# A change to a kernel

A Trainium2 kernel in raw Bass. Each change is traced through the code before it is run; then its result is given, and at the end why.

## The inputs

From the reference program:

~~~python
kernel_name = 'mk_early_fusion_d2_tok_img1024_r4_dbd7f9'
~~~

The reference program's inputs, by name, type and shape:

~~~text
x: float32 [16, 96, 96, 3]
txt: float32 [16, 77, 256]
L0_tok_W_proj: float32 [256, 768]
L0_tok_b_proj: float32 [256]
L0_tok_pos_emb: float32 [36, 256]
L0_attn_qkv_w: float32 [256, 768]
L0_attn_qkv_b: float32 [768]
L0_attn_out_w: float32 [256, 256]
L0_attn_out_b: float32 [256]
L0_ffn_up: float32 [8, 512, 256]
L0_ffn_gate: float32 [8, 512, 256]
L0_ffn_down: float32 [8, 256, 512]
L0_ffn_router: float32 [8, 256]
L0_ffn_w_up_s: float32 [512, 256]
L0_ffn_w_gate_s: float32 [512, 256]
L0_ffn_w_down_s: float32 [256, 512]
L1_attn_in_proj_w: float32 [512, 256]
L1_attn_in_proj_b: float32 [512]
L1_attn_conv_w: float32 [256, 1, 4]
L1_attn_conv_b: float32 [256]
L1_attn_x_proj_w: float32 [96, 256]
L1_attn_x_proj_b: float32 [96]
L1_attn_dt_proj_w: float32 [256, 64]
L1_attn_dt_proj_b: float32 [256]
L1_attn_A_log: float32 [1, 16]
L1_attn_D_param: float32 [256]
L1_attn_out_proj_w: float32 [256, 256]
L1_attn_out_proj_b: float32 [256]
L1_attn_skip_proj_w: float32 [256, 256]
L1_attn_skip_proj_b: float32 [256]
L1_ffn_clip_x: float32 [1]
L1_ffn_clip_down: float32 [1]
L1_ffn_w_gate: float32 [704, 256]
L1_ffn_w_up: float32 [704, 256]
L1_ffn_w_down: float32 [256, 704]
~~~

## The kernel

This version passes the check below. Parts that the changes do not touch are left out, as marked.

~~~python
from contextlib import ExitStack
import numpy as np
import concourse.bass as bass
from concourse import mybir
F32 = mybir.dt.float32
BF16 = mybir.dt.bfloat16
I32 = mybir.dt.int32
ALU = mybir.AluOpType
ACT = mybir.ActivationFunctionType
AX = mybir.AxisListType
P = 128
B, IMG, TXT, D = 16, 36, 77, 256
S = IMG + TXT
SROWS = S // 16 * 16
ATTN_LOADS = 9
T = B * S
KT = D // P
PATCH = 768
PK = PATCH // P
HEADS, HD = 16, 16
QUADS = HEADS // 4
HT8 = P // HD
EXPERTS, HID = 8, 512
HT = HID // P
EPS = 1e-5
LN_OPS, LN_VAR = 11, 7
CHOICE_OPS = 6
WORK = 9472
NEG = -1e30
UP, GATE, DOWN, EW = 0, KT * HID, 2 * KT * HID, 2 * KT * HID + HT * D
STATES, TAPS, RANK = 16, 4, 64
GB = 2
GROUPS = B // GB
N = GB * S
CHUNKS = STATES // 2
FFN, FT, FP = 704, 8, 88
# ... lines 37 to 47 stand in the diff
TAIL_SEQS = 4
EARLY_SEQS, LAST_SEQS = slice(0, B - GB), slice(B - GB, B)
FG = 4
ETILE = 128
ETILES = (T + EXPERTS * (ETILE - 1)) // ETILE
SLOTS = ETILES * ETILE
C_ID, C_MQ, C_MK, C_UP = 0, 128, 128 + S, 128 + 2 * S
C_REP = C_UP + S
C_E8 = C_REP + 32
C_K128 = C_E8 + EXPERTS
NK128 = (T + ETILE - 1) // ETILE
C_TILE = C_K128 + NK128
C_RES = C_TILE + ETILES
C_RES8 = C_RES + EXPERTS * B
NCONST = C_RES8 + EXPERTS
class Seq:
    def __init__(self, eng, sem, base=0):
        self.eng, self.sem, self.base, self.n = eng, sem, base, 0
    def done(self, instruction):
        instruction.then_inc(self.sem, 1)
        self.n += 1
    def wait(self):
        self.eng.wait_ge(self.sem, self.base + self.n)
    def step(self, instruction):
        self.done(instruction)
        self.wait()
def build(nc, a, out):
    ctx = ExitStack()
    with ctx:
        def sb(name, shape, dt=F32):
            return ctx.enter_context(nc.sbuf_tensor(name, shape, dt))
        def sem(name):
            return ctx.enter_context(nc.semaphore(name))
        ps = ctx.enter_context(nc.psum_tensor("ps", [P, 8, 512], F32))
        resid = sb("resid", [S, B, D])
        const = sb("const", [P, NCONST])
        identb = sb("identb", [P, P], BF16)
        mask_q = sb("mask_q", [S, S], BF16)
        mask_k = sb("mask_k", [S, S], BF16)
        ones2 = sb("ones2", [2, P])
        ones = ones2[0:1, :]
        onesf = sb("onesf", [P, P])
        round_at = sb("round_at", [P, 2])
        stats = sb("stats", [S, B, 6])
        lnt = sb("lnt", [S, 6, B])
        mean = sb("mean", [S, B])
        rstd = sb("rstd", [S, B])
        shift = sb("shift", [S, B])
        arena = sb("arena", [P, EXPERTS * EW])
        work = sb("work", [P, WORK])
        ident = const[:, C_ID:C_ID + P]
        def psb(bank):
            return ps[:, bank, :].bitcast(BF16)
        def decay_ps(n):
            return ps[:, 4 + n, 0:KT * N].rearrange("p (q s) -> p q s", s=S)
        def view(store, at, shape, parts=P):
            n = int(np.prod(shape))
            v = store[0:parts, at:at + n]
            if len(shape) > 1:
                names = "abcd"[:len(shape)]
                v = v.rearrange(f"p ({' '.join(names)}) -> p {' '.join(names)}", **{k: s for k, s in zip(names[1:], shape[1:])})
            return v
        class Place:
            def __init__(self, store, at=0):
                self.store, self.at = store, at
            def take(self, shape, parts=P):
                v = view(self.store, self.at, shape, parts)
                self.at += int(np.prod(shape))
                assert self.at <= self.store.shape[1], self.at
                return v
        pl = Place(arena)
        patches = pl.take((PK, B * IMG))
        tok_w = pl.take((PK, D))
        tok_bias = pl.take((KT,))
        pos = pl.take((KT, IMG))
        tokT = pl.take((KT, B * IMG))
        pl = Place(work)
        qk_w = pl.take((KT, 2 * KT, P))
        qk_b = pl.take((2 * KT,))
        v_w = pl.take((KT, D))
# ... lines 128 to 201 left out
        skip_w = pl.take((KT, D))
        outskip_b = pl.take((D,), 2)
# ... lines 204 to 209 left out
        xn3 = [pl.take((D,), S) for _ in range(GB)]
        x3T = [pl.take((KT, N)) for _ in range(2)]
        xpad = pl.take((KT, GB, TAPS - 1 + S))
# ... lines 213 to 283 left out
        xn3_ready, x3T_ps, x3T_ready, xin_ps, res_ps = sem("xn3_ready"), sem("x3T_ps"), sem("x3T_ready"), sem("xin_ps"), sem("res_ps")
# ... lines 285 to 308 left out
        def _(sp):
# ... lines 310 to 319 left out
            for dst, name in ((v_b, "v_b"), (o_b, "o_b")):
                sp.dma_start(dst[0:SROWS], a[name].broadcast_to([SROWS, D])).then_inc(attn_in, 16)
                sp.dma_start(dst[SROWS:S], a[name]).then_inc(attn_in, 16)
            for c, name in enumerate(("clip_x", "clip_h")):
                sp.dma_start(clips[:, c:c + 1], a[name].broadcast_to([P, 1])).then_inc(clip_in, 16)
# ... lines 325 to 327 left out
            sp.dma_start(slots_in.rearrange("(t p) d -> p t d", p=P),
                         zero.unsqueeze(1).broadcast_to([P, ETILES, D])).then_inc(slots_zeroed, 16)
# ... lines 330 to 345 left out
            for dst, name in ((in_w, "in_w"), (in_b, "in_b"), (conv_w, "conv_w"), (conv_b, "conv_b"), (rank_w, "rank_w"),
                              (rank_b, "rank_b"), (bc_w, "bc_w"), (bc_b, "bc_b"), (dt_w, "dt_w"), (dt_b, "dt_b"),
                              (d_par, "d_par"), (out_w, "out_w"), (skip_w, "skip_w"), (outskip_b, "outskip_b")):
                sp.dma_start(dst, a[name]).then_inc(ssm_in, 16)
            sp.dma_start(raw_d, a["f_down"]).then_inc(ffn_d_in, 16)
            sp.dma_start(a_neg, a["a_log"].broadcast_to([P, STATES])).then_inc(ssm_in, 16)
# ... lines 352 to 358 left out
            for g in range(GROUPS):
# ... lines 360 to 365 left out
                sp.dma_start(c_all[par], c_rows[par].unsqueeze(0).broadcast_to([P, STATES, N])).then_inc(c_in[par], 16)
# ... lines 367 to 371 left out
        def pool_attention(pool):
            def spread_keys(b):
                pool.wait_ge(qk_ready, b + 1)
                pool.tensor_tensor(kz, qkT[:, KT:2 * KT, :].unsqueeze(2).broadcast_to([P, KT, 2, S]),
                                   head_mask.unsqueeze(1).unsqueeze(3).broadcast_to([P, KT, 2, S]), ALU.mult).then_inc(kz_ready, 1)
            def spread_queries(b):
                pool.tensor_tensor(qz, qkT[:, 0:KT, :].unsqueeze(2).broadcast_to([P, KT, 2, S]),
                                   head_mask.unsqueeze(1).unsqueeze(3).broadcast_to([P, KT, 2, S]), ALU.mult).then_inc(qz_ready, 1)
# ... lines 380 to 401 left out
        def pool_ssm(pool):
# ... lines 403 to 410 left out
            def step(g, par, c_loads, more=True):
                for c in range(CHUNKS):
# ... lines 413 to 422 left out
                    pool.tensor_tensor(read[kp], state[kp], c_all[par][:, 2 * c:2 * c + 2, :].unsqueeze(2).broadcast_to([P, 2, KT, N]), ALU.mult)\
# ... lines 424 to 438 left out
        def _(pool):
# ... lines 440 to 443 left out
            pool.memset(ones2[:, :], 1.0).then_inc(pool_set, 1)
# ... lines 445 to 605 left out
        def act_ssm(act):
            def turn(g, par):
                act.wait_ge(x3T_ps, g + 1)
                act.activation(x3T[par], ps[:, 0, 0:KT * N].rearrange("p (k s) -> p k s", k=KT), ACT.Copy).then_inc(x3T_ready, 1)
            def normalise(g):
                for r in range(GB):
                    b = GB * g + r
                    act.activation(xn3[r], resid[:, b, :], ACT.Identity, bias=shift[:, bass.ds(b, 1)],
                                   scale=rstd[:, bass.ds(b, 1)]).then_inc(xn3_ready, 1)
            def pad(g):
                act.wait_ge(xin_ps, g + 1)
                for m in range(KT):
                    act.activation(xpad[:, m, :, TAPS - 1:], ps[:, 1, m * N:(m + 1) * N].rearrange("p (b s) -> p b s", b=GB),
# ... lines 619 to 648 left out
            def decays(g, c, par, first=False):
# ... lines 650 to 652 left out
                for n in range(2):
                    if not first:
                        act.wait_ge(state_ready, 2 * k + n + 1)
                    act.activation(decay_ps(n)[:, :, 1:], delta[par].rearrange("p k (b s) -> p (k b) s", b=GB)[:, :, 1:],
                                   ACT.Exp, scale=a_neg[:, 2 * c + n:2 * c + n + 1]).then_inc(decay_ready, 1)
            def step(g, par, more=True, before=True, turn_next=True):
                for c in range(CHUNKS):
# ... lines 660 to 665 left out
                    if more:
                        if c == AT_SILU:
                            silus(g + 1, 1 - par)
                        if c == AT_RANK_OUT:
                            projections(g + 1, 1 - par)
                        if c == AT_SOFTPLUS:
# ... lines 672 to 733 left out
        def dve_tokens(dve):
# ... lines 735 to 744 left out
            for m in range(KT):
                for c in range(2):
                    dve.wait_ge(tok_ps, 2 * m + c + 1)
                    h = B // 2 * IMG
                    dve.tensor_tensor(tokT[:, m, c * h:(c + 1) * h].rearrange("p (b n) -> p b n", n=IMG),
                                      ps[:, 2 * m + c, 0:h].rearrange("p (b n) -> p b n", n=IMG),
                                      pos[:, m, :].unsqueeze(1).broadcast_to([P, B // 2, IMG]), ALU.add).then_inc(tokT_ready, 1)
# ... lines 752 to 756 left out
        def dve_attention(dve):
# ... lines 758 to 761 left out
            def queries_keys(b):
                dve.wait_ge(qk_ps, b + 1)
                dve.tensor_tensor(qkT, ps[:, 1, 0:2 * KT * S].rearrange("p (t s) -> p t s", t=2 * KT),
                                  qk_b.unsqueeze(2).broadcast_to([P, 2 * KT, S]), ALU.add).then_inc(qk_ready, 1)
# ... lines 766 to 771 left out
            def maxima(b):
                for r in range(QUADS):
                    dve.wait_ge(score_ps, QUADS * b + r + 1)
                    dve.tensor_reduce(negmax[:, 0, 4 * r:4 * r + 4].unsqueeze(2), ps[0:S, 3 + r, 0:4 * S].rearrange("p (j s) -> p j s", j=4),
                                      AX.X, ALU.max, negate=True).then_inc(negmax_ready, 1)
                dve.wait_ge(negmax_ready, QUADS * b + QUADS)
                dve.tensor_copy(negmax[:, 1:3, 0:HEADS], negmax[:, 0, 0:HEADS].unsqueeze(1).broadcast_to([S, 2, HEADS])).then_inc(negmax3_ready, 1)
# ... lines 779 to 786 left out
            def weigh(b):
# ... lines 788 to 791 left out
                dve.tensor_tensor(attn_n.rearrange("p (h e) -> p h e", h=HEADS), heads[:, :, 0:HD],
                                  rsum.broadcast_to([S, HEADS, HD]), ALU.mult).then_inc(attn_ready, 1)
# ... lines 794 to 814 left out
            dve.tensor_copy(max_pick, const[0:96, C_REP:C_REP + HEADS].unsqueeze(2).broadcast_to([96, HEADS, P])).then_inc(pick_done, 1)
# ... lines 816 to 834 left out
        def dve_router(dve):
# ... lines 836 to 842 left out
            q.step(dve.tensor_tensor(rpick, logits, rtop.broadcast_to([S, B, EXPERTS]), ALU.is_equal))
            e8 = const[0:S, C_E8:C_E8 + EXPERTS].unsqueeze(1).broadcast_to([S, B, EXPERTS])
            q.step(dve.tensor_tensor(rpick, rpick, e8, ALU.mult))
            q.step(dve.tensor_reduce(rtop, rpick, AX.X, ALU.min))
            q.step(dve.tensor_tensor(chosen, rtop.broadcast_to([S, B, EXPERTS]), e8, ALU.is_equal))
            assert q.n == CHOICE_OPS
            dve.tensor_copy(chosenb[:, :, :], chosen).then_inc(chosen_ready, 1)
        def dve_slots(dve):
# ... lines 851 to 856 left out
            q.step(dve.tensor_tensor(etiles, summed[:, :, B - 1:B].broadcast_to([S, EXPERTS, NK128]),
                                     const[0:S, C_K128:C_K128 + NK128].unsqueeze(1).broadcast_to([S, EXPERTS, NK128]), ALU.is_gt))
# ... lines 859 to 862 left out
            q.step(dve.tensor_tensor(tile_ge, const[0:S, C_TILE:C_TILE + ETILES].unsqueeze(2).broadcast_to([S, ETILES, EXPERTS]),
                                     esum.unsqueeze(1).broadcast_to([S, ETILES, EXPERTS]), ALU.is_ge))
            q.step(dve.tensor_reduce(tile_e, tile_ge, AX.X, ALU.add))
            q.done(dve.tensor_scalar(tile_expert[:, :], tile_e[0:1, :], float(EXPERTS - 1), None, ALU.min))
            q.step(dve.scalar_tensor_tensor(out=summed, in0=ebase.unsqueeze(2).broadcast_to([S, EXPERTS, B]), scalar=float(ETILE),
# ... lines 868 to 1027 left out
        def dve_ssm_tables(dve):
# ... lines 1029 to 1035 left out
            dve.tensor_copy(pick, const[0:96, C_REP:C_REP + 32].unsqueeze(2).broadcast_to([96, 32, P])).then_inc(pick_done, 1)
        def dve_ssm(dve):
# ... lines 1038 to 1050 left out
            def normalise(g):
                for r in range(GB):
                    b = GB * g + r
# ... lines 1054 to 1061 left out
            def drives(g, c, par):
# ... lines 1063 to 1066 left out
                dve.tensor_tensor(drive[kp], dx[par].unsqueeze(1).broadcast_to([P, 2, KT, N]),
                                  ps[:, 2 + kp, 0:2 * N].rearrange("p (n s) -> p n s", n=2).unsqueeze(2).broadcast_to([P, 2, KT, N]),
# ... lines 1069 to 1081 left out
            def add_resid(g):
                dve.wait_ge(ssm_ps, g + 1)
                r = resid[:, bass.ds(GB * g, GB), :]
                dve.tensor_tensor(r, ps[0:S, 7, :].rearrange("p (b d) -> p b d", b=GB), r, ALU.add).then_inc(resid3_ready, 1)
                dve.wait_ge(resid3_ready, g + 1)
                for q in range(GB):
                    dve.bn_stats(stats[:, GB * g + q, :], resid[:, GB * g + q, :]).then_inc(stats_done, 1)
            def step(g, par, more=True, before=True, turn_next=True):
                for c in range(CHUNKS):
# ... lines 1091 to 1096 left out
                    if more and c == AT_STEPS:
# ... lines 1098 to 1159 left out
        def pe_attention(pe):
# ... lines 1161 to 1167 left out
            def queries_keys(b):
                pe.wait_ge(xT_ready, b + 1)
                for t in range(2 * KT):
                    for k in range(KT):
                        last = pe.matmul(ps[:, 1, t * S:(t + 1) * S], qk_w[:, k, t, :], xT[:, k, :],
                                         start=k == 0, stop=k == KT - 1, skip_group_check=True)
                last.then_inc(qk_ps, 1)
            def values(b):
                for k in range(KT):
                    last = pe.matmul(ps[0:S, 0, 0:D], xT[:, k, :], v_w[:, k, :], start=k == 0, stop=k == KT - 1, skip_group_check=True)
                last.then_inc(v_ps, 1)
            def scores(b):
                pe.wait_ge(kz_ready, b + 1)
                for t in range(KT):
                    for r in range(QUADS):
                        rows = slice(32 * r, 32 * r + 32)
                        pe.matmul(ps[0:S, 3 + r, 2 * t * S:2 * (t + 1) * S], qkT[rows, t, :], kz[rows, t, :, :],
                                  start=t == 0, stop=False, tile_position=(32 * r, 0), skip_group_check=True)
                for r in range(QUADS):
                    mask(r, mask_q, stop=True).then_inc(score_ps, 1)
            def scores_t(b):
                pe.wait_ge(qz_ready, b + 1)
                for half in range(2):
                    pe.wait_ge(negmax_ready, 4 * b + 2 * half + 2)
                    for t in range(KT):
                        for r in range(2 * half, 2 * half + 2):
                            rows = slice(32 * r, 32 * r + 32)
                            pe.matmul(ps[0:S, 3 + r, 2 * t * S:2 * (t + 1) * S], qkT[rows, KT + t, :], qz[rows, t, :, :],
                                      start=t == 0, stop=False, tile_position=(32 * r, 0), skip_group_check=True)
                for r in range(QUADS):
                    mask(r, mask_k, stop=False)
            def mask(r, m, stop):
                return pe.matmul(ps[0:S, 3 + r, 0:4 * S], identb[0:S, 0:S], m[:, :].unsqueeze(1).broadcast_to([S, 4, S]),
                                 start=False, stop=stop, skip_group_check=True)
# ... lines 1202 to 1204 left out
            def less_max(b):
                pe.wait_ge(nm_hi_ready, 2 * b + 2)
                pe.wait_ge(nm3_ready, 2 * b + 2)
                for r in range(QUADS):
                    for j in range(4):
                        last = pe.matmul(ps[0:S, 3 + r, j * S:(j + 1) * S], max_pick[:, 4 * r + j, 0:S], nm3, start=False, stop=True, skip_group_check=True)
                    last.then_inc(scoreT_ps, 1)
            def weighted(b):
                pe.wait_ge(v_ready, b + 1)
                for r in range(QUADS):
                    pe.wait_ge(probs_ready, QUADS * b + r + 1)
                    for j in range(4):
                        c = slice(32 * j, 32 * j + 32)
                        last = pe.matmul(ps[c, 7, r * S:(r + 1) * S], vh[:, 4 * r + j, :], probs[:, r, j, :],
                                         start=True, stop=True, tile_position=(0, 32 * j), skip_group_check=True)
# ... lines 1220 to 1276 left out
        def pe_score(pe, b):
            pe.wait_ge(xT2_ready, b + 1)
            for k in range(KT):
                last = pe.matmul(ps[0:S, 7, b * EXPERTS:(b + 1) * EXPERTS], xT2[:, k, b * S:(b + 1) * S], router_w[:, k, :],
                                 start=k == 0, stop=k == KT - 1, skip_group_check=True)
# ... lines 1282 to 1302 left out
        def pe_shared(pe):
            pe.wait_ge(xT2_ready, B)
            def group(g):
# ... lines 1306 to 1314 left out
                for pair in range(2):
                    pe.wait_ge(sresid_ready, 2 * g + pair + 1)
                    for r in range(2):
                        for m in range(HT):
                            b = 2 * pair + r
                            last = pe.matmul(ps[0:S, pair, r * D:(r + 1) * D], s_hT[:, m, b * S:(b + 1) * S],
                                             sh_w[:, DOWN + m * D:DOWN + (m + 1) * D], start=m == 0, stop=m == HT - 1,
                                             skip_group_check=True)
# ... lines 1323 to 1396 left out
        def pe_ffn(pe):
# ... lines 1398 to 1415 left out
                    pe.wait_ge((hid_even, fup_ready)[m % 2], g * (FT // 2) + m // 2 + 1)
                    for bank, w, done in ((2 * pair, gq, fgate_ps), (2 * pair + 1, uq, fup_ps)):
                        for k in range(KT):
                            last = pe.matmul(ps[0:FP, bank, 0:4 * S], w[:, k, m * FP:(m + 1) * FP], xqT[:, k, bass.ds(g * 4 * S, 4 * S)],
                                             start=k == 0, stop=k == KT - 1)
                        last.then_inc(done, 1)
            scales(1, FP)
            pe.wait_ge(dscale_ready, KT)
            for k in range(KT):
                last = pe.matmul(ps[:, 6, k * P:(k + 1) * P], onesf[:, :], diag_d[:, k, :], start=True, stop=True, skip_group_check=True)
            last.then_inc(dscaleT_ps, 1)
            for b in range(B):
                pe.wait_ge((hq_even, hq_odd)[b // 2 % 2], b // 4 + 1)
                if b >= 4:
                    pe.wait_ge(fy_ready, b - 3)
                for m in range(FT):
                    last = pe.matmul(ps[0:S, b % 4, 0:D], hq[:, m, b * S:(b + 1) * S], dq[:, m, :], start=m == 0, stop=m == FT - 1)
                last.then_inc(fdown_ps, 1)
        def pe_ssm(pe):
            def turn(g, first=False):
                pe.wait_ge(xn3_ready, GB * g + GB)
                if not first:
                    pe.wait_ge(proj_ready, 4 * g)
                for k in range(KT):
                    for r in range(GB):
                        last = pe.transpose(ps[:, 0, k * N + r * S:k * N + (r + 1) * S], xn3[r][:, k * P:(k + 1) * P], ident[0:S, 0:S])
                last.then_inc(x3T_ps, 1)
            def project_in(g, par, half, first=False):
                pe.wait_ge(x3T_ready, g + 1)
                if not first:
                    pe.wait_ge(softplus_ready, g)
                for m in range(half * KT, half * KT + KT):
                    for k in range(KT):
                        last = pe.matmul(ps[:, 1 - m // KT, m % KT * N:(m % KT + 1) * N], in_w[:, k, m * P:(m + 1) * P], x3T[par][:, k, :],
                                         start=k == 0, stop=k == KT - 1, skip_group_check=True)
                    if m % KT == KT - 1:
                        last.then_inc((xin_ps, res_ps)[m // KT], 1)
            def convolve(g):
                pe.wait_ge(xpad_ready, KT * g + KT)
                for m in range(KT):
                    for t in range(TAPS):
                        last = pe.matmul(ps[:, 1, m * N:(m + 1) * N], conv_diag[:, m, t, :], xpad[:, m, :, t:t + S],
                                         start=t == 0, stop=t == TAPS - 1, skip_group_check=True)
                last.then_inc(conv_ps, 1)
            def project_x(g, par):
                pe.wait_ge(xc_ready, KT * g + KT)
                pe.wait_ge(res_ready, KT * g + KT)
                for w, rows, at in ((rank_w, RANK, 0), (bc_w, 96, N)):
                    for k in range(KT):
                        last = pe.matmul(ps[0:rows, 0, at:at + N], w[:, k, :], xc[par][:, k, :], start=k == 0, stop=k == KT - 1,
                                         skip_group_check=True)
                last.then_inc(proj_ps, 1)
            def project_dt(g):
                pe.wait_ge(proj_ready, 4 * g + 1)
                for m in range(KT):
                    last = pe.matmul(ps[:, 1, m * N:(m + 1) * N], dt_w[:, m * P:(m + 1) * P], rankT, start=True, stop=True, skip_group_check=True)
                last.then_inc(dt_ps, 1)
            def spread(g, c, par):
                k, kp = g * CHUNKS + c, c % 2
                if c == 0:
                    pe.wait_ge(bc3_ready, 2 * g + 2)
                    pe.wait_ge(proj_ready, 4 * g + 4)
                pe.wait_ge(drive_ready, k + 1)
                for n in range(2):
                    last = pe.matmul(ps[:, 2 + kp, n * N:(n + 1) * N], pick[:, 2 * c + n, :], bc3[par], start=True, stop=True, skip_group_check=True)
                last.then_inc(b_ps, 1)
            def reduce(g, c, par):
                k, kp = g * CHUNKS + c, c % 2
                if c == 0:
                    pe.wait_ge(yT_ready, g + 1)
                    for m in range(KT):
                        pe.matmul(ps[:, 6, m * N:(m + 1) * N], d_diag[:, m, :], xc[par][:, m, :], start=m == 0, stop=False,
                                  skip_group_check=True)
                if c < CHUNKS - 1:
                    pe.wait_ge(pair_ready, (CHUNKS - 1) * g + c + 1)
                    pe.matmul(ps[:, 6, 0:KT * N], ident, read[kp][:, 0].rearrange("p k s -> p (k s)"), start=False,
                              stop=False, skip_group_check=True).then_inc(read_used, 1)
                else:
                    pe.wait_ge(read_ready, k + 3)
                    for n in range(2):
# ... lines 1496 to 1507 stand in the diff
                    for k in range(KT):
                        last = pe.matmul(ps[0:S, 7, r * D:(r + 1) * D], yT[:, k, r * S:(r + 1) * S], out_w[:, k, :], start=False,
                                         stop=k == KT - 1, skip_group_check=True)
                last.then_inc(ssm_ps, 1)
            def step(g, par, more=True, before=True, turn_next=True):
                for c in range(CHUNKS):
                    if c < CHUNKS - 1:
                        spread(g, c + 1, par)
                    elif more:
                        spread(g + 1, 0, 1 - par)
                    if not before and c <= OPENING:
                        project_in(1, 1, c)
                    if c == 0 and before:
                        reduce(g - 1, CHUNKS - 1, 1 - par)
                    if more:
                        if c == (AT_CONV if before else OPENING):
                            convolve(g + 1)
                        if c == AT_DT:
                            project_dt(g + 1)
                    if turn_next:
                        if c == AT_TURN:
                            turn(g + 2)
                        if c >= AT_IN:
                            project_in(g + 2, par, c - AT_IN)
                    if c > 0:
                        reduce(g, c - 1, par)
                    if before and c == AT_OUT:
# ... lines 1535 to 1544 stand in the diff
            turn(0, first=True)
            for half in range(2):
                project_in(0, 0, half, first=True)
            convolve(0)
            project_x(0, 0)
            project_dt(0)
            turn(1)
            spread(0, 0, 0)
            step(0, 0, before=False)
            with pe.Fori(0, (GROUPS - 4) // 2) as i:
                for half in range(2):
                    step(2 * i + 1 + half, 1 - half)
            step(GROUPS - 3, 1)
            step(GROUPS - 2, 0, turn_next=False)
            step(GROUPS - 1, 1, more=False, turn_next=False)
            reduce(GROUPS - 1, CHUNKS - 1, 1)
            project_out(GROUPS - 1)
        @block.tensor
        def _(pe):
            pe_tokens(pe)
            pe_attention(pe)
            pe_router(pe)
            pe_shared(pe)
            pe_experts(pe)
            pe_weights_down(pe)
            pe_ssm(pe)
            pe_ffn(pe)
def _constants():
    c = np.zeros((P, NCONST), np.float32)
    c[:, C_ID:C_ID + P] = np.eye(P)
    q, k = np.arange(S)[:, None], np.arange(S)[None, :]
    c[:S, C_MQ:C_MQ + S] = np.where(k > q, NEG, 0.0)
    c[:S, C_MK:C_MK + S] = np.where(k < q, NEG, 0.0)
    c[:S, C_UP:C_UP + S] = k > q
    c[:, C_REP:C_REP + 32] = np.tile(np.eye(32), (4, 1))
    c[:, C_E8:C_E8 + EXPERTS] = np.arange(EXPERTS) - EXPERTS
    c[:, C_K128:C_K128 + NK128] = ETILE * np.arange(NK128)
    c[:, C_TILE:C_TILE + ETILES] = np.arange(ETILES)
    c[:, C_RES:C_RES + EXPERTS * B] = np.arange(EXPERTS * B) % B > 0
    c[:, C_RES8:C_RES8 + EXPERTS] = 1.0
    return c
def _tiles(w, parts=P):
    return np.ascontiguousarray(w.reshape(-1, parts, w.shape[-1]).transpose(1, 0, 2))
def _layout(x, n):
    a = {}
    img = np.asarray(x["x"])
    a["patches"] = _tiles(np.ascontiguousarray(img.reshape(B, 6, 16, 6, 16, 3).transpose(2, 4, 5, 0, 1, 3)).reshape(PATCH, B * IMG))
    a["tok_w"] = _tiles(n["L0_tok_W_proj"].T)
    a["tok_b"] = n["L0_tok_b_proj"].reshape(KT, P).T
    a["pos"] = _tiles(n["L0_tok_pos_emb"].T)
    a["txt"] = n["txt"]
    qkv, qkv_b = n["L0_attn_qkv_w"], n["L0_attn_qkv_b"]
    a["qk_w"] = _tiles(qkv[:, :2 * D]).reshape(P, KT, 2 * KT, P)
    a["qk_b"] = qkv_b[:2 * D].reshape(2 * KT, P).T
    heads = np.array([8 * (j // 2) + 2 * r + j % 2 for r in range(QUADS) for j in range(4)])
    dims = (heads[:, None] * HD + np.arange(HD)[None, :]).reshape(-1)
    a["v_w"], a["v_b"] = _tiles(qkv[:, 2 * D:][:, dims]), qkv_b[None, 2 * D:][:, dims]
    a["o_w"], a["o_b"] = _tiles(n["L0_attn_out_w"][dims]), n["L0_attn_out_b"][None]
    a["head_mask"] = (np.arange(P)[:, None] // HD % 2 == np.arange(2)[None, :]).astype(np.float32)
    a["router_w"] = _tiles(n["L0_ffn_router"].T)
    def expert(gate, up, down):
        return np.concatenate([_tiles(w.T).reshape(P, -1) for w in (up, gate, down)], axis=1)
    a["sh_w"] = expert(n["L0_ffn_w_gate_s"], n["L0_ffn_w_up_s"], n["L0_ffn_w_down_s"])
    a["ex_w"] = np.stack([expert(n["L0_ffn_gate"][e], n["L0_ffn_up"][e], n["L0_ffn_down"][e]) for e in range(EXPERTS)])
    m = {k: n["L1_attn_" + k] for k in ("in_proj_w", "in_proj_b", "conv_w", "conv_b", "x_proj_w", "x_proj_b", "dt_proj_w",
                                        "dt_proj_b", "A_log", "D_param", "out_proj_w", "out_proj_b", "skip_proj_w", "skip_proj_b")}
    a["in_w"], a["in_b"] = _tiles(m["in_proj_w"].T), m["in_proj_b"].reshape(2 * KT, P).T
    a["conv_w"] = m["conv_w"].reshape(KT, P, TAPS).transpose(1, 0, 2)
    a["conv_b"] = m["conv_b"].reshape(KT, P).T
    a["rank_w"], a["rank_b"] = _tiles(m["x_proj_w"][:RANK].T), m["x_proj_b"][:RANK, None]
    a["bc_w"] = _tiles(np.tile(m["x_proj_w"][RANK:], (3, 1)).T)
    a["bc_b"] = np.tile(m["x_proj_b"][RANK:], 3)[:, None]
    a["dt_w"], a["dt_b"] = m["dt_proj_w"].T, m["dt_proj_b"].reshape(KT, P).T
    a["a_log"], a["d_par"] = m["A_log"], m["D_param"].reshape(KT, P).T
    a["out_w"], a["skip_w"] = _tiles(m["out_proj_w"].T), _tiles(m["skip_proj_w"].T)
    a["outskip_b"] = np.stack([m["out_proj_b"], m["skip_proj_b"]])
    a["f_gate"] = n["L1_ffn_w_gate"].reshape(FT, FP, D).transpose(1, 0, 2)
    a["f_up"] = n["L1_ffn_w_up"].reshape(FT, FP, D).transpose(1, 0, 2)
    a["f_down"] = _tiles(n["L1_ffn_w_down"])
    a["clip_x"], a["clip_h"] = n["L1_ffn_clip_x"][None], n["L1_ffn_clip_down"][None]
# ... lines 1625 to 1637 left out
~~~

## The check

Each version is built for the chip and then run in the instruction-level simulator with its race detector on. The run must end, and the outputs must be finite and agree with the reference within bounds. A version can fail by a data race, a semaphore race, a deadlock, NaN or inf, wrong values, a read of memory that it has not written, or a refusal by the build. The simulator fills memory that was never written with NaN and refuses most reads of bytes that still belong to an earlier tile.

## Change 1, to the kernel above

~~~diff
--- before.py
+++ after.py
@@ -37,11 +37,11 @@
 QMAX = 127.0
 ROUND = 1.5 * 2.0 ** 23
 S4 = S + S % 2
-AT_CONV, AT_SILU, AT_RANK, AT_RANK_OUT, AT_DT, AT_SOFTPLUS, AT_STEPS = 0, 1, 2, 3, 3, 4, 5
+AT_CONV, AT_SILU, AT_RANK, AT_RANK_OUT, AT_DT, AT_SOFTPLUS, AT_STEPS = 0, 1, 2, 3, 4, 4, 5
 AT_GATE, AT_OUT, AT_RESID = 1, 1, 2
 AT_NORMALISE, AT_TURN, AT_IN, AT_PAD = 4, 5, 6, 7
 OPENING = 1
-AT_SKIP = 4
+AT_SKIP = (3, 5)
 FIRST_SEQS, OTHER_SEQS = slice(0, 2 * GB), slice(2 * GB, B)
 BUT_ONE_SEQS, ONE_SEQ = slice(0, B - 1), slice(B - 1, B)
 ROUTER_BANKS = (0, 1, 3, 4)
@@ -1496,12 +1496,13 @@
                         last = pe.matmul(ps[:, 6, 0:KT * N], ident, read[kp][:, n].rearrange("p k s -> p (k s)"), start=False,
                                          stop=n == 1, skip_group_check=True)
                     last.then_inc(read_used, 1)
-            def skip(g, par):
-                for r in range(GB):
-                    for k in range(KT):
-                        pe.matmul(ps[0:S, 7, r * D:(r + 1) * D], x3T[par][:, k, r * S:(r + 1) * S], skip_w[:, k, :], start=r == 0 and k == 0,
-                                  stop=False, skip_group_check=True)
-                    pe.matmul(ps[0:S, 7, r * D:(r + 1) * D], ones2[:, 0:S], outskip_b, start=False, stop=False, skip_group_check=True)
+            def skip(g, par, r):
+                if r == 0:
+                    pe.matmul(ps[0:S, 7, 0:GB * D].rearrange("p (b d) -> p b d", b=GB), ones2[:, 0:S],
+                              outskip_b.unsqueeze(1).broadcast_to([2, GB, D]), start=True, stop=False, skip_group_check=True)
+                for k in range(KT):
+                    pe.matmul(ps[0:S, 7, r * D:(r + 1) * D], x3T[par][:, k, r * S:(r + 1) * S], skip_w[:, k, :], start=False,
+                              stop=False, skip_group_check=True)
             def project_out(g):
                 pe.wait_ge(yT_ready, g + 2)
                 for r in range(GB):
@@ -1535,10 +1536,10 @@
                         project_out(g - 1)
                     if more and c == AT_RANK:
                         project_x(g + 1, 1 - par)
-                    if c == AT_SKIP:
+                    if c in AT_SKIP:
                         if before:
                             pe.wait_ge(resid3_ready, g)
-                        skip(g, par)
+                        skip(g, par, AT_SKIP.index(c))
             pe.wait_ge(diag_done, KT * (TAPS + 1))
             pe.wait_ge(pick_done, 2)
             pe.wait_ge(wqT_ready, 2 + 2 * FT + 4)
~~~

### Trace

1. The diff, hunk by hunk.
- Hunk 1a: `AT_DT` goes from 3 to 4. `project_dt(g + 1)` moves one chunk later on TensorE. It touches PSUM bank 1, `rankT`, `proj_ready` and `dt_ps`.
- Hunk 1b: `AT_SKIP` goes from 4 to `(3, 5)`.
- Hunk 2: `skip` takes `r`. One bias matmul with `start=True` covers bank 7, columns 0:512. The `x3T[par]` by `skip_w` matmuls all have `start=False`.
- Hunk 3: `skip` is called at c = 3 (r = 0) and c = 5 (r = 1), each behind `wait_ge(resid3_ready, g)`.

2. Numbers. S = 113, N = 226, KT = 2, D = 256, GB = 2, CHUNKS = 8, GROUPS = 8. GB·D = 512 fp32 is 2048 bytes, one whole bank, which is the limit of one matmul output.

3. The new bias matmul. The stationary operand `ones2[:, 0:S]` is [2, 113]. The moving operand is `outskip_b` [2, 256], viewed as [2, 2, 256] with step 0 in the middle dim, 512 elements in all. The output is [113, 2, 256]. Partitions come from dim 0 with size 2 on both inputs, and the later dims step along the row only. A step-0 middle dim on a TensorE moving operand also stands in `mask` (`broadcast_to([S, 4, S])`), in bf16 with 452 columns. The Trainium skill, TensorE: Matmul & The Clock Gate, gives 128×512 as the moving maximum for all dtypes, so 512 fp32 fits. The result is `out_proj_b + skip_proj_b` in both halves. Both operands were read by the old `skip` and have the same writers, `pool.memset(ones2...)` and the `ssm_in` load.

4. Accumulation in bank 7. Does any later matmul overwrite instead of add? The Trainium skill, PSUM — Partial Sum Buffer, states that a first matmul clears the bits of the bank on the quadrants it writes and sets them on its own columns. Here 113 partitions span four quadrants, and all 512 columns are written, so every bit is set at c = 3. The r = 0 matmuls add on 0:256, and at c = 5 the r = 1 matmuls add on 256:512. `project_out(g)` adds at c = 1 of the next step. The printed SSM matmuls in between write banks 0, 1, 2, 3 and 6, and none carries a start on bank 7. The sum has the same terms as before, in another order.

5. Bank 7 against VectorE. `add_resid(g - 1)` reads `ps[0:S, 7, :]` and increments `resid3_ready` to g. Step 1 waits for 1 at c = 3, step 4 for 4, step 7 for 7. Can the earlier wait block for ever? `add_resid(g - 1)` waits `ssm_ps >= g`, which `project_out(g - 1)` raises at c = 1, and `AT_RESID` is 2. By the constants, VectorE at chunk 2 needs TensorE work up to chunk 1 (`spread`, `project_out`), which all stands ahead of the wait, the last item of c = 3. `project_dt`, now at c = 4, feeds `dt_ps`, which belongs to the softplus at chunk 4. The VectorE `step` body is left out. The repeat wait at c = 5 is already met. In step 0 `before` is false and no wait is made; bank 7's last earlier users are in left-out phases, and TensorE has by then passed `xn3_ready` and `x3T_ready`.

6. `project_dt` at c = 4. Bank 1 is written after `proj_ready >= 4g + 1`, which is unchanged. The next writer, `project_in(g + 2, par, 0)` at c = 6, waits `softplus_ready >= g + 2`. Is there a cycle with ScalarE at chunk 4? TensorE at c = 4 first runs `spread(g, 5)`, which waits `drive_ready >= k + 1` with k = 8g + 5. This frees bank 3 from chunk 3's drive, VectorE work that reads `dx[par]` of group g and not the softplus of g + 1. `project_dt` stands before `reduce(g, 3)`. The decays for chunk 5 are not among the printed waits of `spread(g, 5)`. No cycle follows from the printed lines.

7. `x3T[par]` at c = 5. Who overwrites it? TensorE runs `turn(g + 2)` at c = 5, ahead of `skip` in the same chunk, and ends with `last.then_inc(x3T_ps, 1)`. ScalarE's `turn` is:
`act.wait_ge(x3T_ps, g + 1)`
`act.activation(x3T[par], ps[:, 0, 0:KT * N]..., ACT.Copy).then_inc(x3T_ready, 1)`
There are two buffers. `project_in(g + 2, par, c - AT_IN)` reads `x3T[par]` as group g + 2, so ScalarE's `turn(g + 2)` writes the same buffer that `skip(g, par, r)` reads as group g.

8. Old order, step 0. At c = 4 `skip(0, 0)` read `x3T[0]`. At c = 5 the transposes raised `x3T_ps` to 3, and ScalarE then wrote `x3T[0]`. The Trainium skill, PSUM — Partial Sum Buffer, states that matmuls start and complete in program order, and a transpose is a matmul, so the increment covered the reads.

9. New order, step 0. At c = 3 `skip(0, 0, 0)` reads columns 0:113 of `x3T[0]`, still before the transposes and so covered. At c = 5 the sequence is `spread(0, 6)`, `turn(2)` raising `x3T_ps` to 3, `reduce(0, 4)`, then `skip(0, 0, 1)`, which reads `x3T[0][:, k, 113:226]` for k = 0, 1. ScalarE's write of all 452 elements is released by `x3T_ps >= 3`, issued before those reads. The skip matmuls increment nothing, and ScalarE's `turn` holds no other wait. TensorE's wait on `x3T_ready >= 3` comes at c = 6, after the reads.

10. Could a left-out ScalarE wait close it? The ScalarE `step` lines that call `turn` are left out. The next TensorE increments after the skip are `b_ps` in `spread(0, 7)`, and then `project_in(2, 0, 0)` blocks until the copy is done. The printed ScalarE waits are `state_ready`, `xin_ps` and `x3T_ps`. `state_ready >= 2k + n + 1` with value up to 2k + 2 frees the decay banks of the chunk before, which does not follow from `spread(0, 7)`. No printed line orders the copy after the reads. In the other direction, `reduce(0, 4)` waits `pair_ready >= 5`, which has no printed tie to the copy of group 2; an order that way would feed group 2's tokens to group 0's second sequence.

11. Other trips. Steps 1 to 5 repeat the pair, step 3 on `x3T[1]` with `x3T_ps` at 6. Steps 6 and 7 have `turn_next=False`, so no write meets their reads.

12. Weighing. The bias matmul is legal and the accumulation is unchanged (steps 3, 4). The moved waits show no cycle in the printed lines (steps 5, 6). The read of `x3T[0]` by `skip(0, 0, 1)` and ScalarE's overwrite in `turn(2)` have no ordering on any schedule, first at c = 5 of step 0. Wrong values are possible only as a later consequence, since the detector meets the pair during the run. The forecast is a data race on `x3T`.

Verdict before the run: it fails with a data race (chance of passing: 4 in 100).

### Result

The version failed with a data race.

~~~text
RaceCondition: Single-core race (core 0)
WRITE(arena) without proper synchronization with prior op READ(arena) which is PE instruction #1919, but this WRITE is only synchronized with PE instructions through #1917.
Prior Instruction I-5213 :  PE Matmult out=[dt.float32@ps_set+3840:[[4096, 113], [1, 256]]] in=[dt.float32@sh_w_set+2148:[[3072, 128], [1, 256]], dt.float32@arena_set+625:[[24576, 128], [1, 113]]] start_tensor_calc=False stop_tensor_calc=False tile_size=(128, 128) tile_position=(0, 0) 
Current Instruction I-1159 : ACT Activation wait:S[x3T_ps]>=3 out=[dt.float32@arena_set+512:[[24576, 128], [1, 452]]] in=[dt.float32@ps_set:[[4096, 128], [1, 452]], 0, 1, 0] func=ActivationFunctionType.Copy  update:S[x3T_ready]++1
~~~

## Trying a fix

Step 9 found it: PE #1919 reads `arena_set+625`, column 113 of `x3T[0]` at 512, into bank 7 column 256; ACT's `x3T_ps`>=3 covers PE only through #1917. The second `skip` half must precede `turn`; chunk 4 does this and keeps the split.

~~~diff
--- before.py
+++ after.py
@@ -42,5 +42,5 @@
 AT_NORMALISE, AT_TURN, AT_IN, AT_PAD = 4, 5, 6, 7
 OPENING = 1
-AT_SKIP = (3, 5)
+AT_SKIP = (3, 4)
 FIRST_SEQS, OTHER_SEQS = slice(0, 2 * GB), slice(2 * GB, B)
 BUT_ONE_SEQS, ONE_SEQ = slice(0, B - 1), slice(B - 1, B)
~~~

Both halves now issue before `turn(g + 2)`, so its `x3T_ps` increment covers every read of `x3T[par]` in every step. The bias matmul still comes first in bank 7, and no wait moves earlier. What remains is the change's own risk: `resid3_ready` awaited at chunk 3 from step 1 on, `project_dt` at chunk 4, and the reordered sums. The left-out VectorE `step` could hide a cycle there, but `AT_RESID` is 2, so a pass is likely. Chance of passing: 91 in 100.

The patched version passed the check.

The run confirms that the race is gone and no other fault shows; the patched version was not run on a chip. The patch cures the fault and gives up the skip half at chunk 5. Placing the `turn(g + 2)` call after the skip block could keep it; this was not tried. "no wait moves earlier" is false: the second `resid3_ready` wait moves from chunk 5 to 4, already met. "in every step" fails for steps 6 and 7, which issue no `turn`. The remark on VectorE's `step` guesses at left-out lines.

## Why change 1 failed

The rule comes from the code: the only wait printed in ScalarE's `turn` is `act.wait_ge(x3T_ps, g + 1)`, so its copy into `x3T[par]` is ordered only after TensorE work up to the transposes. Before the change, `AT_SKIP = 4` stood below `AT_TURN`, which protected both halves.

A chip is exposed too (not run): engines are ordered only through semaphores, so the copy can land first and spoil group 0's skip term.

The trace in hindsight. Steps 7 to 9 decided it, and they hold: they tied the buffer of group g to group g + 2 and placed the second half after the releasing increment. Step 6 gives the wait `proj_ready >= 4g + 1` in the own g of `project_dt`; the call is `project_dt(g + 1)`, so in the step's g the value is 4g + 5.

Step 10 rested on ScalarE's left-out `step` lines; the message settles it, since it finds no order between the copy and the read. Step 5 rested on the left-out VectorE `step` body and on bank 7's earlier users. The patched version keeps the bias matmul, the wait at c = 3 and `AT_DT` at 4, and passes with them together, which bears out the outcome of steps 3 to 6 for the simulator only.

To carry over. When a schedule constant moves a read of a double-buffered tile to a later chunk, find the increment that releases the next writer of that buffer and check that the read is still ordered before it. For matmuls, which complete in program order, and an increment attached to a later matmul or transpose, that means issued before it, including the order of items inside the same chunk.
